# A change to a kernel

A Trainium2 kernel in Tile for eight cores. Each change is traced through the code before it is run; then its result is given, and at the end why.

## The inputs

From the reference program:

~~~python
kernel_name = 'mk_macaron_d1_jaxref_r8_068b1b'
_drawn_inputs = setup_float32
def setup_float32(seed: int=0):
    np.random.seed(seed)
    _w = jnp.asarray
    def _L0_attn_setup():
        import jax, jax.numpy as jnp
        import numpy as np
        HEADS = 16
        PHI = (1.0 + np.sqrt(5.0)) / 2.0
        def phi_bias(L):
            pos = jnp.arange(L, dtype=jnp.float32) * PHI % 1.0
            dist = jnp.abs(pos[:, None] - pos[None, :])
            return jnp.log(jnp.exp(-dist) + 1e-08)
        key = jax.random.key(0)
        k1, k2, k3, k4 = jax.random.split(key, 4)
        B, L, D = (2, 256, 128)
        x = jax.random.normal(k1, (B, L, D), dtype=jnp.float32)
        w_qkv = jax.random.normal(k2, (D, 3 * D), dtype=jnp.float32) * D ** (-0.5)
        w_proj = jax.random.normal(k3, (D, D), dtype=jnp.float32) * D ** (-0.5)
        b_proj = jax.random.normal(k4, (D,), dtype=jnp.float32) * 0.01
        return {'x': x, 'w_qkv': w_qkv, 'w_proj': w_proj, 'b_proj': b_proj}
    _L0_attn_in = _L0_attn_setup()
    def _L0_ffn_setup():
        import jax, jax.numpy as jnp
        import numpy as np
        DIM = 128
        HIDDEN = 512
        E = 8
        B, S = (2, 512)
        key = jax.random.key(0)
        ks = jax.random.split(key, 8)
        sd = 1.0 / np.sqrt(DIM)
        sh = 1.0 / np.sqrt(HIDDEN)
        return {'x': jax.random.normal(ks[0], (B, S, DIM), dtype=jnp.float32), 'router_w': jax.random.uniform(ks[1], (DIM, E), jnp.float32, -sd, sd), 'router_b': jax.random.uniform(ks[2], (E,), jnp.float32, -sd, sd), 'w1': jax.random.uniform(ks[3], (E, DIM, 2 * HIDDEN), jnp.float32, -sd, sd), 'b1': jax.random.uniform(ks[4], (E, 2 * HIDDEN), jnp.float32, -sd, sd), 'w2': jax.random.uniform(ks[5], (E, HIDDEN, DIM), jnp.float32, -sh, sh), 'b2': jax.random.uniform(ks[6], (E, DIM), jnp.float32, -sh, sh)}
    _L0_ffn_in = _L0_ffn_setup()
    _d = {'L0_attn_x': _L0_attn_in['x'], 'L0_attn_w_qkv': _L0_attn_in['w_qkv'], 'L0_attn_w_proj': _L0_attn_in['w_proj'], 'L0_attn_b_proj': _L0_attn_in['b_proj'], 'L0_ffn_router_w': _L0_ffn_in['router_w'], 'L0_ffn_router_b': _L0_ffn_in['router_b'], 'L0_ffn_w1': _L0_ffn_in['w1'], 'L0_ffn_b1': _L0_ffn_in['b1'], 'L0_ffn_w2': _L0_ffn_in['w2'], 'L0_ffn_b2': _L0_ffn_in['b2']}
    _x0 = _d['L0_attn_x']
    _d['L0_attn_x'] = jax.random.normal(jax.random.fold_in(jax.random.key(0), 1), (4, 1024, 128), dtype=_x0.dtype)
    del _x0
    return _d
def setup_float32(seed=0):
    import zlib
    import numpy as np
    out = dict(_drawn_inputs(seed))
    spreads = {}
    factors = {'L0_attn_b_proj': 3.85, 'L0_ffn_b1': 3.219}
    for name, (base, spread) in spreads.items():
        noise = np.random.default_rng([zlib.crc32(name.encode()), seed]).standard_normal(out[name].shape)
        drawn = base * np.exp(spread * noise) if base else spread * noise
        out[name] = jnp.asarray(drawn.astype(out[name].dtype))
    for name, factor in factors.items():
        out[name] = (out[name] * factor).astype(out[name].dtype)
    return out
def setup_inputs():
    return {k: jnp.asarray(v).astype(jnp.bfloat16) for k, v in setup_float32(0).items()}
~~~

## The kernel

This version passes the check below. Lines that stand in the diff are not repeated here, as marked.

~~~python
import numpy as np
import ml_dtypes
import concourse.bass as bass
import concourse.tile as tile
from concourse import mybir
from concourse.replica_groups import get_cc_xor_peer_info
BF = mybir.dt.bfloat16
F32 = mybir.dt.float32
I32 = mybir.dt.int32
AF = mybir.ActivationFunctionType
ALU = mybir.AluOpType
AX = mybir.AxisListType
ET = mybir.EngineType
H, DH, D, L, E, HID = 16, 8, 128, 1024, 8, 512
SCALE = DH ** -0.5
EPS = 1e-5
SAFE = 60.0
G8 = [list(range(8))]
def input_shard_spec():
    return {"L0_attn_x": (("core_a", "core_b"), "hbm", None)}
def _tables():
    phi = np.float32((1.0 + np.sqrt(5.0)) / 2.0)
    pos = (np.arange(L, dtype=np.float32) * phi) % np.float32(1.0)
    w = np.exp(-np.abs(pos[:, None] - pos[None, :])) + np.float32(1e-8)
    p = np.arange(128)
    mult = np.zeros((2, 128, 8, 512), np.float32)
    qrow = np.zeros((2, 4, 128, 1024), np.float32)
    for h in range(2):
        q = np.concatenate([512 * h + 4 * p + f for f in range(4)])
        k = np.concatenate([512 * (h if kt < 4 else 1 - h) + 4 * p + kt % 4 for kt in range(8)])
        for kt in range(8):
            mult[h, :, kt, :] = w[np.ix_(k[128 * kt:128 * kt + 128], q)]
# ... lines 33 to 42 stand in the diff
    rw_in, rb_in = ins["L0_ffn_router_w"], ins["L0_ffn_router_b"]
    w1_in, b1_in, w2_in, b2_in = ins["L0_ffn_w1"], ins["L0_ffn_b1"], ins["L0_ffn_w2"], ins["L0_ffn_b2"]
    wqkv_in, wp_in, bp_in = ins["L0_attn_w_qkv"], ins["L0_attn_w_proj"], ins["L0_attn_b_proj"]
    bf16 = ml_dtypes.bfloat16
    mult_np, addt_np, qrow_np = _tables()
    hd = np.arange(128)
    misc = np.zeros((128, 8 + 1 + 16 + 128), np.float32)
    misc[:, 0:8] = np.arange(8)
    misc[:, 8] = (hd % 32) == 8
    misc[:, 9:25] = (hd[:, None] // 8) == np.arange(16)[None, :]
    misc[:, 25:153] = (hd[:, None] // 8) == (hd[None, :] // 8)
    identb_d = nc.inline_tensor(np.eye(128, dtype=np.float32).astype(bf16), name="identb_d")
    misc_d = nc.inline_tensor(misc, name="misc_d")
    mult_d = nc.inline_tensor(mult_np, name="mult_d")
    addt_d = nc.inline_tensor(addt_np, name="addt_d")
    qrow_d = nc.inline_tensor(qrow_np, name="qrow_d")
    half = nc.sync.partition_id() % 2
# ... lines 60 to 66 stand in the diff
    ):
        x_sb = cp.tile([128, 4, 128], BF, name="x_sb")
        nc.sync.dma_start(x_sb[:], x_in[0, :, :].rearrange("(p f) d -> p f d", f=4))
        identb = cp.tile([128, 128], BF, name="identb")
        nc.scalar.dma_start(identb[:], identb_d[:, :])
        rwb = cp.tile([128, 8], BF, name="rwb")
        nc.scalar.dma_start(rwb[:], rw_in[:, :])
        rbb = cp.tile([128, 8], BF, name="rbb")
        nc.scalar.dma_start(rbb[:], rb_in[:].unsqueeze(0).to_broadcast([128, 8]))
        misc_sb = cp.tile([128, 153], F32, name="misc_sb")
        nc.scalar.dma_start(misc_sb[:], misc_d[:, :])
        iota8, onecol, hsel, blk = misc_sb[:, 0:8], misc_sb[:, 8:9], misc_sb[:, 9:25], misc_sb[:, 25:153]
        b1_sb = cp.tile([8, 1024], BF, name="b1_sb")
        nc.scalar.dma_start(b1_sb[:], b1_in[:, :])
        b2_sb = cp.tile([8, 128], BF, name="b2_sb")
        nc.scalar.dma_start(b2_sb[:], b2_in[:, :])
        w1_sb = [cp.tile([128, 2, 1024], BF, name=f"w1_sb{i}") for i in range(4)]
        for i in range(4):
            nc.sync.dma_start(w1_sb[i][:], w1_in[2 * i:2 * i + 2, :, :].rearrange("e d f -> d e f"))
        w2_sb = [cp.tile([128, 8, 128], BF, name=f"w2_sb{i}") for i in range(4)]
        for i in range(4):
            nc.sync.dma_start(w2_sb[i][:], w2_in[:, i * 128:(i + 1) * 128, :].rearrange("e p d -> p e d"))
        wqkv_sb = cp.tile([128, 384], BF, name="wqkv_sb")
        nc.scalar.dma_start(wqkv_sb[:], wqkv_in[:, :])
        wp_sb = cp.tile([128, 128], BF, name="wp_sb")
        nc.scalar.dma_start(wp_sb[:], wp_in[:, :])
# ... lines 93 to 103 stand in the diff
        nc.vector.tensor_copy(rwf[:], rwb[:])
        negh = cp.tile([128, 4], F32, name="negh")
        nc.vector.memset(negh[:], -0.5)
        quart = cp.tile([128, 16], F32, name="quart")
        nc.gpsimd.memset(quart[:], 0.25)
        zer = cp.tile([1, 512], BF, name="zer")
        nc.gpsimd.memset(zer[:], 0.0)
        b2x = cp.tile([8, 128], BF, name="b2x")
        nc.gpsimd.tensor_scalar(b2x[:], b2_sb[:], 2.0, None, ALU.mult)
        wq_pad = cp.tile([128, 2, 16, 32], BF, name="wq_pad")
        nc.gpsimd.memset(wq_pad[:], 0.0)
        nc.gpsimd.tensor_copy(wq_pad[:, :, :, 0:8],
                              wqkv_sb[:, 0:256].rearrange("p (s h d) -> p s h d", s=2, h=16))
        v_sb = [cp.tile([128, 2, 16, 32], BF, name=f"v_sb{i}") for i in range(4)]
        for i in range(4):
            nc.gpsimd.memset(v_sb[i][:], 0.0)
            nc.gpsimd.memset(v_sb[i][:, :, :, 8:9], 1.0)
        gp = pmm.tile([128, 512], F32, name="gp", tag="mm")
        nc.tensor.matmul(gp[:, 0:128], lhsT=wqkv_sb[:, 128:256], rhs=wqkv_sb[:, 128:256], start=True, stop=True)
        gm = cp.tile([128, 128], F32, name="gm")
        nc.vector.tensor_tensor(gm[:], gp[:, 0:128], blk, ALU.mult)
        gp2 = pmm.tile([128, 512], F32, name="gp2", tag="mm")
        nc.tensor.matmul(gp2[:, 0:128], lhsT=gm[:], rhs=gm[:], start=True, stop=True)
        g2 = cp.tile([128, 128], F32, name="g2")
        g2s = cp.tile([128, 1], F32, name="g2s")
        nc.scalar.activation(g2[:], gp2[:, 0:128], AF.Square, accum_out=g2s[:])
        gp3 = pmm.tile([128, 512], F32, name="gp3", tag="mm")
        nc.tensor.matmul(gp3[:, 0:16], lhsT=g2s[:].to_broadcast([128, 128]), rhs=hsel, start=True, stop=True)
        lam4 = cp.tile([128, 16], F32, name="lam4")
        nc.vector.tensor_copy(lam4[:], gp3[:, 0:16])
# ... lines 134 to 248 stand in the diff
                inc = 0
                for arm in tc.SwitchCoreId([ET.Pool]):
                    pi = get_cc_xor_peer_info(arm.logical, 1, node_id_4=arm.node_id_4)
                    cc.remote_dma(peer[c][:], xkT[c][:], remote_sem=recv, pid=pi.peer_pid,
# ... lines 253 to 269 stand in the diff
            nc.vector.tensor_tensor(bd[:], qn[:].rearrange("p (f h) -> p f h", f=2),
# ... lines 271 to 368 stand in the diff
                (recv,) = cc.sems
                for arm in tc.SwitchCoreId([ET.Pool]):
                    rank = arm.logical % 8
                    if rank:
                        pi = get_cc_xor_peer_info(arm.logical, rank, node_id_4=arm.node_id_4)
                        cc.remote_dma(fin[c][:, rank, :], x3[c][:].rearrange("p f d -> p (f d)"), remote_sem=recv,
                                      pid=pi.peer_pid, routing_id=pi.peer_routing_id, dma_engine_mask=pi.peer_dma_mask)
                    else:
                        inc = 0
                        cc.wait_entry_barrier(synchronizes=[fin[c][:]])
                        for r in range(1, 8):
                            src = get_cc_xor_peer_info(arm.logical ^ r, r, node_id_4=arm.node_id_4)
                            inc += bin(src.peer_dma_mask).count("1")
                        cc.wait_inc(recv, inc, acquire=[fin[c][:]])
# ... lines 383 to 404 stand in the diff
~~~

## The check

Each version is built for the chip and then run in the instruction-level simulator with its race detector on. The run must end, and the outputs must be finite and agree with the reference within bounds. A version can fail by a data race, a semaphore race, a deadlock, NaN or inf, wrong values, a read of memory that it has not written, or a refusal by the build. The simulator fills memory that was never written with NaN and refuses most reads of bytes that still belong to an earlier tile. Tile gives a tile its slot at its first write; tiles of one tag take their slots in the order in which the code first writes them, while other ready work may be reordered; a deadlock over slots is found when the kernel is built.

## Change 1, to the kernel above

~~~diff
--- before.py
+++ after.py
@@ -33,10 +33,10 @@
         for f in range(4):
             qrow[h, f] = np.log(w[np.ix_(512 * h + 4 * p + f, k)]) / np.float32(SCALE)
     mult = mult.reshape(2, 128, 8 * 512)
-    addt = np.log(mult) / np.float32(SCALE)
+    addt = (np.log(mult) / np.float32(SCALE)).reshape(2, 128, 8, 512)[:, :, :, 256:512].reshape(2, 128, 8 * 256)
     return mult.astype(ml_dtypes.bfloat16), addt.astype(ml_dtypes.bfloat16), qrow.reshape(2, 4, 128, 1024)
-def _pe_bias(c, kp, g, hp):
-    return (g + kp + hp) % 3 == 0
+def _pe_bias(c, kt, g):
+    return c == 1 and g == 3
 def kernel(tc: tile.TileContext, ins: dict, outs: list) -> None:
     nc = tc.nc
     x_in, out = ins["L0_attn_x"], outs[0]
@@ -60,7 +60,9 @@
     with (
         tc.sbuf_pool(name="const", bufs=1) as cp,
         tc.sbuf_pool(name="work", bufs=3) as wk,
-        tc.sbuf_pool(name="pbp", bufs=6) as ppool,
+        tc.sbuf_pool(name="pbp", bufs=8) as ppool,
+        tc.sbuf_pool(name="slow", bufs=1) as sp1,
+        tc.sbuf_pool(name="two", bufs=2) as wk2,
         tc.psum_pool(name="pbig", bufs=2) as pbig,
         tc.psum_pool(name="pav", bufs=1) as pav,
         tc.psum_pool(name="pmm", bufs=2) as pmm,
@@ -93,11 +95,12 @@
         bpb = cp.tile([128, 128], BF, name="bpb")
         nc.scalar.dma_start(bpb[:], bp_in[:].unsqueeze(0).to_broadcast([128, 128]))
         wmul = [cp.tile([128, 2, 512], BF, name=f"wmul{i}") for i in range(4)]
-        wadd = [cp.tile([128, 2, 512], BF, name=f"wadd{i}") for i in range(4)]
-        for i in range(4):
-            for tab, dr in ((wmul, mult_d), (wadd, addt_d)):
-                nc.sync.dma_start(tab[i][:].rearrange("p k q -> p (k q)"),
-                                  dr[bass.ds(half, 1), :, 1024 * i:1024 * (i + 1)].rearrange("o p k -> (o p) k"))
+        for i in (0, 2, 1, 3):
+            nc.sync.dma_start(wmul[i][:].rearrange("p k q -> p (k q)"),
+                              mult_d[bass.ds(half, 1), :, 1024 * i:1024 * (i + 1)].rearrange("o p k -> (o p) k"))
+        wadd = cp.tile([128, 8, 256], BF, name="wadd")
+        nc.sync.dma_start(wadd[:].rearrange("p k q -> p (k q)"),
+                          addt_d[bass.ds(half, 1), :, :].rearrange("o p k -> (o p) k"))
         identf = cp.tile([128, 128], F32, name="identf")
         nc.vector.tensor_copy(identf[:], identb[:])
         rwf = cp.tile([128, 8], F32, name="rwf")
@@ -134,115 +137,174 @@
         kap = cp.tile([128, 16], F32, name="kap")
         nc.gpsimd.tensor_tensor(kap[:], lam4[:], quart[:], ALU.pow)
         nc.gpsimd.tensor_scalar(kap[:], kap[:], SCALE * SCALE * 128.0 * 1.05, None, ALU.mult)
-        def ln_stats(xf, tag):
-            st = wk.tile([128, 6], F32, name="st_" + tag, tag="st")
-            nc.vector.bn_stats(st[:], xf)
-            mv = wk.tile([128, 2], F32, name="mv_" + tag, tag="mv")
-            nc.vector.bn_aggr(mv[:], st[:])
-            ve = wk.tile([128, 1], F32, name="ve_" + tag, tag="ve")
-            nc.vector.tensor_scalar(ve[:], mv[:, 1:2], EPS, None, ALU.add)
-            rs = wk.tile([128, 1], F32, name="rs_" + tag, tag="rs")
-            nc.gpsimd.tensor_tensor(rs[:], ve[:], negh[:, 0:1], ALU.pow)
-            return mv, rs
-        def ffn_tile(xf, dst, tag, act_evac):
-            mv, rs = ln_stats(xf, tag)
-            xn = wk.tile([128, 128], F32, name=f"xn_{tag}", tag="xn")
-            nc.vector.tensor_scalar(xn[:], xf, mv[:, 0:1], rs[:], ALU.subtract, ALU.mult)
-            xnb = wk.tile([128, 128], BF, name=f"xnb_{tag}", tag="xnb")
-            nc.gpsimd.tensor_copy(xnb[:], xn[:])
-            pt = pmm.tile([128, 512], F32, name=f"pt_{tag}", tag="mm")
-            nc.tensor.transpose(pt[:, 0:128], xn[:], identf[:])
-            xnT = wk.tile([128, 128], F32, name=f"xnT_{tag}", tag="xnT")
-            nc.vector.tensor_copy(xnT[:], pt[:, 0:128])
-            pl = pmm.tile([128, 512], F32, name=f"pl_{tag}", tag="mm")
-            nc.tensor.matmul(pl[:, 0:8], lhsT=xnT[:], rhs=rwf[:], start=True, stop=True)
-            lg = wk.tile([128, 8], F32, name=f"lg_{tag}", tag="lg")
-            nc.vector.tensor_tensor(lg[:], pl[:, 0:8], rbb[:], ALU.add)
-            mx = wk.tile([128, 8], F32, name=f"mx_{tag}", tag="mx")
-            nc.vector.max(mx[:], lg[:])
-            ix = wk.tile([128, 8], mybir.dt.uint32, name=f"ix_{tag}", tag="ix")
-            nc.vector.max_index(ix[:], mx[:], lg[:])
-            ixf = wk.tile([128, 1], F32, name=f"ixf_{tag}", tag="ixf")
-            nc.vector.tensor_copy(ixf[:], ix[:, 0:1])
-            mk = wk.tile([128, 8], F32, name=f"mk_{tag}", tag="mk")
-            nc.vector.tensor_scalar(mk[:], iota8, ixf[:], None, ALU.is_equal)
-            dg = wk.tile([128, 8, 128], BF, name=f"dg_{tag}", tag="dg")
-            for e in range(8):
-                nc.vector.tensor_scalar(dg[:, e, :], identb[:], mk[:, e:e + 1], None, ALU.mult)
-            px = pbig.tile([128, 1024], F32, name=f"px_{tag}", tag="big")
-            xm = wk.tile([128, 1024], BF, name=f"xm_{tag}", tag="xm")
+        wide = [None, 0]
+        def bank(tag):
+            if wide[0] is None:
+                t = pmm.tile([128, 512], F32, name=tag, tag="mm")
+                return t[:, :]
+            wide[1] += 1
+            m = wide[1] % 3
+            if m == 0:
+                t = pmm.tile([128, 512], F32, name=tag, tag="mm")
+                return t[:, :]
+            if m == 1:
+                wide[0] = pbig.tile([128, 1024], F32, name=tag, tag="big")
+                return wide[0][:, 0:512]
+            return wide[0][:, 512:1024]
+        def set_wide(on):
+            wide[0], wide[1] = (0 if on else None), 0
+        def rstd(mv, n, tag):
+            ve = wk.tile([128, 4], F32, name="ve_" + tag, tag="ve")
+            nc.vector.tensor_scalar(ve[:, 0:n], mv[:, 0:n, 1], EPS, None, ALU.add)
+            rs = wk.tile([128, 4], F32, name="rs_" + tag, tag="rs")
+            nc.gpsimd.tensor_tensor(rs[:, 0:n], ve[:, 0:n], negh[:, 0:n], ALU.pow)
+            return rs
+        def ln_stats(xv, n, tag):
+            st = wk.tile([128, 4, 6], F32, name="st_" + tag, tag="st")
+            mv = wk.tile([128, 4, 2], F32, name="mv_" + tag, tag="mv")
+            for i in range(n):
+                nc.vector.bn_stats(st[:, i, :], xv[:, i, :])
+            for i in range(n):
+                nc.vector.bn_aggr(mv[:, i, :], st[:, i, :])
+            return mv, rstd(mv, n, tag)
+        def copy(act, o, i):
+            if act:
+                nc.scalar.copy(o, i)
+            else:
+                nc.vector.tensor_copy(o, i)
+        def route(xv, n, tag, act, res):
+            mv, rs = ln_stats(xv, n, tag)
+            yield
+            xn = wk.tile([128, 4, 128], F32, name=f"xn_{tag}", tag="xn")
+            xnb = wk.tile([128, 4, 128], BF, name=f"xnb_{tag}", tag="xnb")
+            for i in range(n):
+                nc.vector.tensor_scalar(xn[:, i, :], xv[:, i, :], mv[:, i, 0:1], rs[:, i:i + 1],
+                                        ALU.subtract, ALU.mult)
+                nc.gpsimd.tensor_copy(xnb[:, i, :], xn[:, i, :])
+            yield
+            pt = bank(f"pt_{tag}")
+            for i in range(n):
+                nc.tensor.transpose(pt[:, i * 128:(i + 1) * 128], xn[:, i, :], identf[:])
+            xnT = wk.tile([128, 512], F32, name=f"xnT_{tag}", tag="xnT")
+            copy(act, xnT[:, 0:n * 128], pt[:, 0:n * 128])
+            yield
+            yield
+            pl = bank(f"pl_{tag}")
+            for i in range(n):
+                nc.tensor.matmul(pl[:, 8 * i:8 * i + 8], lhsT=xnT[:, i * 128:(i + 1) * 128], rhs=rwf[:],
+                                 start=True, stop=True)
+            lg = wk.tile([128, 4, 8], F32, name=f"lg_{tag}", tag="lg")
+            nc.vector.tensor_tensor(lg[:, 0:n, :], pl[:, 0:8 * n].rearrange("p (n e) -> p n e", e=8),
+                                    rbb[:].unsqueeze(1).to_broadcast([128, n, 8]), ALU.add)
+            mx = wk.tile([128, 4, 8], F32, name=f"mx_{tag}", tag="mx")
+            ix = wk.tile([128, 4, 8], mybir.dt.uint32, name=f"ix_{tag}", tag="ix")
+            for i in range(n):
+                nc.vector.max(mx[:, i, :], lg[:, i, :])
+            for i in range(n):
+                nc.vector.max_index(ix[:, i, :], mx[:, i, :], lg[:, i, :])
+            ixf = wk.tile([128, 4], F32, name=f"ixf_{tag}", tag="ixf")
+            nc.vector.tensor_copy(ixf[:, 0:n], ix[:, 0:n, 0])
+            mk = wk.tile([128, 4, 8], F32, name=f"mk_{tag}", tag="mk")
+            nc.vector.tensor_tensor(mk[:, 0:n, :], iota8.unsqueeze(1).to_broadcast([128, n, 8]),
+                                    ixf[:, 0:n].unsqueeze(2).to_broadcast([128, n, 8]), ALU.is_equal)
+            yield
+            dg = wk2.tile([128, 4, 8, 128], BF, name=f"dg_{tag}", tag="dg")
+            for i in range(n):
+                for e in range(8):
+                    eng = nc.vector if act else nc.gpsimd
+                    eng.tensor_scalar(dg[:, i, e, :], identb[:], mk[:, i, e:e + 1], None, ALU.mult)
+            yield
+            pm = bank(f"pm_{tag}")
+            for i in range(n):
+                nc.tensor.transpose(pm[0:8, i * 128:(i + 1) * 128], mk[:, i, :], identf[:])
+            mkT = wk.tile([8, 512], BF, name=f"mkT_{tag}", tag="mkT")
+            nc.vector.tensor_copy(mkT[:, 0:n * 128], pm[0:8, 0:n * 128])
+            res.append((xnb, dg, mkT))
+            yield
+        def ffn(rt, o, xv, dst, tag, act):
+            xnb, dg, mkT = rt
+            xm = wk2.tile([128, 8, 256], BF, name=f"xm_{tag}", tag="xm")
             for i in range(2):
-                nc.tensor.matmul(px[:, 512 * i:512 * i + 512], lhsT=xnb[:],
-                                 rhs=dg[:, 4 * i:4 * i + 4, :].rearrange("p e t -> p (e t)"), start=True, stop=True)
-            nc.vector.tensor_copy(xm[:, 0:512], px[:, 0:512])
-            if act_evac:
-                nc.scalar.copy(xm[:, 512:1024], px[:, 512:1024])
-            else:
-                nc.vector.tensor_copy(xm[:, 512:1024], px[:, 512:1024])
-            pm = pmm.tile([128, 512], F32, name=f"pm_{tag}", tag="mm")
-            nc.tensor.transpose(pm[0:8, 0:128], mk[:], identf[:])
-            mkT = wk.tile([8, 128], BF, name=f"mkT_{tag}", tag="mkT")
-            nc.vector.tensor_copy(mkT[:], pm[0:8, 0:128])
-            ph = pbig.tile([128, 1024], F32, name=f"ph_{tag}", tag="big")
-            for i in (1, 0):
-                hs = slice(512 * i, 512 * i + 512)
-                nc.tensor.matmul(ph[:, hs], lhsT=mkT[:], rhs=b1_sb[:, hs], start=True, stop=False)
+                for q in range(2):
+                    px = bank(f"px_{tag}{i}{q}")
+                    nc.tensor.matmul(px, lhsT=xnb[:, o + i, :],
+                                     rhs=dg[:, o + i, 4 * q:4 * q + 4, :].rearrange("p e t -> p (e t)"),
+                                     start=True, stop=True)
+                    copy(act and q, xm[:, 4 * q:4 * q + 4, 128 * i:128 * i + 128],
+                         px.rearrange("p (e t) -> p e t", e=4))
+                    yield
+            uT = wk.tile([128, 4, 256], BF, name=f"uT_{tag}", tag="uT")
+            mt = mkT[:, 128 * o:128 * o + 256]
+            for hc in range(4):
+                ph = bank(f"ph_{tag}{hc}")
+                for s_ in (1, 0):
+                    cs = slice(512 * s_ + 128 * hc, 512 * s_ + 128 * hc + 128)
+                    po_ = ph[:, 256 * s_:256 * s_ + 256]
+                    nc.tensor.matmul(po_, lhsT=b1_sb[:, cs], rhs=mt, start=True, stop=False)
+                    for e in range(8):
+                        nc.tensor.matmul(po_, lhsT=w1_sb[e // 2][:, e % 2, cs], rhs=xm[:, e, :],
+                                         start=False, stop=e == 7)
+                        if e % 4 == 3:
+                            if e == 7 and s_ == 0:
+                                th = wk.tile([128, 256], BF, name=f"th_{tag}{hc}", tag="th")
+                                nc.scalar.activation(th[:], ph[:, 256:512], AF.Tanh, scale=0.5)
+                                nc.vector.scalar_tensor_tensor(uT[:, hc, :], th[:], 1.0, ph[:, 0:256],
+                                                               ALU.add, ALU.mult)
+                            yield
+            for i in range(2):
+                ym = wk.tile([128, 1024], BF, name=f"ym_{tag}{i}", tag="ym")
+                for q in range(2):
+                    hs = slice(512 * q, 512 * q + 512)
+                    py = bank(f"py_{tag}{i}{q}")
+                    for hc in range(4):
+                        nc.tensor.matmul(py, lhsT=uT[:, hc, 128 * i:128 * i + 128],
+                                         rhs=w2_sb[hc][:, 4 * q:4 * q + 4, :].rearrange("p e d -> p (e d)"),
+                                         start=hc == 0, stop=hc == 3)
+                        if hc == 1:
+                            yield
+                    copy(act and q, ym[:, hs], py)
+                    yield
+                if i == 0:
+                    ym0 = ym
+            for i in range(2):
+                yy = (ym0, ym)[i]
+                po = bank(f"po_{tag}{i}")
+                nc.tensor.matmul(po[:, 0:128], lhsT=mkT[:, 128 * (o + i):128 * (o + i) + 128], rhs=b2x[:],
+                                 start=True, stop=False)
                 for e in range(8):
-                    nc.tensor.matmul(ph[:, hs], lhsT=xm[:, 128 * e:128 * e + 128], rhs=w1_sb[e // 2][:, e % 2, hs],
+                    nc.tensor.matmul(po[:, 0:128], lhsT=dg[:, o + i, e, :], rhs=yy[:, 128 * e:128 * e + 128],
                                      start=False, stop=e == 7)
-            th = wk.tile([128, 512], BF, name=f"th_{tag}", tag="th")
-            nc.scalar.activation(th[:], ph[:, 512:1024], AF.Tanh, scale=0.5)
-            u = wk.tile([128, 512], BF, name=f"u_{tag}", tag="u")
-            nc.vector.scalar_tensor_tensor(u[:], th[:], 1.0, ph[:, 0:512], ALU.add, ALU.mult)
-            pu = pmm.tile([128, 1024], BF, name=f"pu_{tag}", tag="mm")
-            for hc in range(4):
-                nc.tensor.transpose(pu[:, hc * 128:(hc + 1) * 128], u[:, hc * 128:(hc + 1) * 128], identb[:])
-            uT = wk.tile([128, 512], BF, name=f"uT_{tag}", tag="uT")
-            nc.vector.tensor_copy(uT[:], pu[:, 0:512])
-            py = pbig.tile([128, 1024], F32, name=f"py_{tag}", tag="big")
-            ym = wk.tile([128, 1024], BF, name=f"ym_{tag}", tag="ym")
-            for i in range(2):
-                hs = slice(512 * i, 512 * i + 512)
-                for hc in range(4):
-                    nc.tensor.matmul(py[:, hs], lhsT=uT[:, hc * 128:(hc + 1) * 128],
-                                     rhs=w2_sb[hc][:, 4 * i:4 * i + 4, :].rearrange("p e d -> p (e d)"),
-                                     start=hc == 0, stop=hc == 3)
-                if i and act_evac:
-                    nc.scalar.copy(ym[:, hs], py[:, hs])
-                else:
-                    nc.vector.tensor_copy(ym[:, hs], py[:, hs])
-            po = pmm.tile([128, 512], F32, name=f"po_{tag}", tag="mm")
-            nc.tensor.matmul(po[:, 0:128], lhsT=mkT[:], rhs=b2x[:], start=True, stop=False)
-            for e in range(8):
-                nc.tensor.matmul(po[:, 0:128], lhsT=dg[:, e, :], rhs=ym[:, 128 * e:128 * e + 128], start=False, stop=e == 7)
-            nc.vector.scalar_tensor_tensor(dst, po[:, 0:128], 0.25, xf, ALU.mult, ALU.add)
-        x1 = cp.tile([128, 4, 128], F32, name="x1")
-        x1b = cp.tile([128, 4, 128], F32, name="x1b")
+                nc.vector.scalar_tensor_tensor(dst[:, i, :], po[:, 0:128], 0.25, xv[:, o + i, :], ALU.mult, ALU.add)
+                yield
+        x1 = [cp.tile([128, 2, 128], F32, name=f"x1_{c}") for c in range(2)]
+        x1b = [cp.tile([128, 2, 128], F32, name=f"x1b{c}") for c in range(2)]
         xkT = [cp.tile([128, 256], BF, name=f"xkT{c}") for c in range(2)]
         peer = [cp.tile([128, 256], BF, name=f"peer{c}") for c in range(2)]
         qT = [cp.tile([128, 4, 256], BF, name=f"qT{c}") for c in range(2)]
         kT = [cp.tile([128, 4, 256], BF, name=f"kT{i}") for i in range(4)]
+        flags = [cp.tile([1, 1], I32, name=f"flag{c}") for c in range(2)]
         def keys_values(i, xx):
             pk = pbig.tile([128, 4, 256], F32, name=f"pk{i}", tag="big")
             for g in range(4):
                 nc.tensor.matmul(pk[:, g, :], lhsT=wq_pad[:, 1, 4 * g:4 * g + 4, :].rearrange("p h d -> p (h d)"),
                                  rhs=xx[:], start=True, stop=True)
             nc.vector.tensor_scalar(kT[i][:], pk[:], onecol, None, ALU.add)
-            pv = pmm.tile([128, 512], F32, name=f"pv{i}", tag="mm")
+            pv = bank(f"pv{i}")
             for f in range(2):
                 nc.tensor.matmul(pv[:, f * 128:(f + 1) * 128], lhsT=xx[:, f * 128:(f + 1) * 128],
                                  rhs=wqkv_sb[:, 256:384], start=True, stop=True)
-            nc.vector.tensor_copy(v_sb[i][:, :, :, 0:8],
-                                  pv[:, 0:256].rearrange("p (f h d) -> p f h d", f=2, h=16))
+            nc.scalar.copy(v_sb[i][:, :, :, 0:8], pv[:, 0:256].rearrange("p (f h d) -> p f h d", f=2, h=16))
         def qkv(c):
+            mv, rs = ln_stats(x1[c], 2, f"m{c}")
+            yield
+            xn2 = wk.tile([128, 2, 128], BF, name=f"xn2_{c}", tag="xn2")
+            for f in range(2):
+                nc.vector.tensor_scalar(xn2[:, f, :], x1[c][:, f, :], mv[:, f, 0:1], rs[:, f:f + 1],
+                                        ALU.subtract, ALU.mult)
+            yield
             pk = pmm.tile([128, 1024], BF, name=f"pkx{c}", tag="mm")
             for f in range(2):
-                xf = x1[:, 2 * c + f, :]
-                mv, rs = ln_stats(xf, f"m{c}{f}")
-                xn2 = wk.tile([128, 128], BF, name=f"xn2_{c}{f}", tag="xn2")
-                nc.vector.tensor_scalar(xn2[:], xf, mv[:, 0:1], rs[:], ALU.subtract, ALU.mult)
-                nc.tensor.transpose(pk[:, f * 128:(f + 1) * 128], xn2[:], identb[:])
-                nc.gpsimd.tensor_tensor(x1b[:, 2 * c + f, :], xf, bpb[:], ALU.add)
+                nc.tensor.transpose(pk[:, f * 128:(f + 1) * 128], xn2[:, f, :], identb[:])
             nc.vector.tensor_copy(xkT[c][:], pk[:, 0:256])
             with tc.collective(replica_groups=G8, shared_outs=[peer[c][:]], sems=1, stream=f"kv{c}") as cc:
                 (recv,) = cc.sems
@@ -253,17 +315,24 @@
                                   routing_id=pi.peer_routing_id, dma_engine_mask=pi.peer_dma_mask)
                     inc = bin(pi.peer_dma_mask).count("1")
                 cc.wait_inc(recv, inc, acquire=[peer[c][:]])
+            for f in range(2):
+                nc.gpsimd.tensor_tensor(x1b[c][:, f, :], x1[c][:, f, :], bpb[:], ALU.add)
+            yield
             pq = pbig.tile([128, 4, 256], F32, name=f"pq{c}", tag="big")
             for g in range(4):
                 nc.tensor.matmul(pq[:, g, :], lhsT=wq_pad[:, 0, 4 * g:4 * g + 4, :].rearrange("p h d -> p (h d)"),
                                  rhs=xkT[c][:], start=True, stop=True)
-            nc.vector.tensor_copy(qT[c][:], pq[:])
-            pb = pmm.tile([128, 512], F32, name=f"pqt{c}", tag="mm")
+            nc.scalar.copy(qT[c][:], pq[:])
+            yield
+            pb = bank(f"pqt{c}")
             for f in range(2):
                 nc.tensor.matmul(pb[:, f * 128:(f + 1) * 128], lhsT=xkT[c][:, f * 128:(f + 1) * 128],
                                  rhs=wqkv_sb[:, 0:128], start=True, stop=True)
             sq = wk.tile([128, 256], F32, name=f"sq{c}", tag="sq")
             nc.scalar.activation(sq[:], pb[:, 0:256], AF.Square)
+            yield
+            keys_values(c, xkT[c])
+            yield
             qn = wk.tile([128, 32], F32, name=f"qn{c}", tag="qn")
             nc.vector.tensor_reduce(qn[:], sq[:].rearrange("p (h d) -> p h d", d=8), AX.X, ALU.add)
             bd = wk.tile([128, 2, 16], F32, name=f"bd{c}", tag="bd")
@@ -271,98 +340,117 @@
                                     kap[:].unsqueeze(1).to_broadcast([128, 2, 16]), ALU.mult)
             bm = wk.tile([128, 1], F32, name=f"bm{c}", tag="bm")
             nc.vector.tensor_reduce(bm[:], bd[:].rearrange("p f h -> p (f h)"), AX.X, ALU.max)
-            pbm = pmm.tile([128, 512], F32, name=f"pbm{c}", tag="mm")
+            yield
+            pbm = bank(f"pbm{c}")
             nc.tensor.transpose(pbm[0:1, 0:128], bm[:], identf[:])
             b1m = wk.tile([1, 1], F32, name=f"b1m{c}", tag="b1m")
             nc.vector.tensor_reduce(b1m[:], pbm[0:1, 0:128], AX.X, ALU.max)
-            flag = cp.tile([1, 1], I32, name=f"flag{c}")
-            nc.vector.tensor_scalar(flag[:], b1m[:], SAFE * SAFE, None, ALU.is_gt)
-            keys_values(c, xkT[c])
+            nc.vector.tensor_scalar(flags[c][:], b1m[:], SAFE * SAFE, None, ALU.is_gt)
+            yield
             keys_values(2 + c, peer[c])
-            return flag
-        def true_max(c):
+            yield
+        def load_flag(c):
+            return nc.values_load(flags[c][0:1, 0:1], engines=[ET.PE, ET.DVE, ET.SP, ET.Activation], min_val=0,
+                                  max_val=1,
+                                  skip_runtime_bounds_check_because="the flag is the result of a comparison")
+        def true_max(c, kps, tag):
             for f in range(2):
-                bq = wk.tile([128, 1024], F32, name=f"bq{c}{f}", tag="bq")
+                bq = sp1.tile([128, 1024], F32, name=f"bq{tag}{f}", tag="bq")
                 nc.sync.dma_start(bq[:], qrow_d[bass.ds(half, 1), 2 * c + f, :, :].rearrange("o p k -> (o p) k"))
-                mp = wk.tile([128, 16, 32], BF, name=f"mp{c}{f}", tag="mp")
+                mp = sp1.tile([128, 16, 32], BF, name=f"mp{tag}{f}", tag="mp")
                 nc.vector.memset(mp[:], 0.0)
-                ms = wk.tile([128, 16], F32, name=f"ms{c}{f}", tag="ms")
+                ms = wk.tile([128, 16], F32, name=f"ms{tag}{f}", tag="ms")
+                n = len(kps)
                 for h in range(16):
                     g, r = h // 4, 32 * (h % 4)
-                    sx = pbig.tile([128, 1024], F32, name=f"sx{c}{f}{h}", tag="big")
-                    for i in range(4):
+                    sx = pbig.tile([128, 1024], F32, name=f"sx{tag}{f}{h}", tag="big")
+                    sj = sp1.tile([128, 1024], F32, name=f"sj{tag}{f}{h}", tag="sj")
+                    for i, kp in enumerate(kps):
                         nc.tensor.matmul(sx[:, 256 * i:256 * i + 256], lhsT=qT[c][r:r + 32, g, 128 * f:128 * f + 128],
-                                         rhs=kT[i][r:r + 32, g, :], start=True, stop=True, tile_position=(r, 0))
-                    sj = wk.tile([128, 1024], F32, name=f"sj{c}{f}{h}", tag="sj")
-                    nc.vector.tensor_tensor(sj[:], sx[:], bq[:], ALU.add)
-                    nc.vector.tensor_reduce(ms[:, h:h + 1], sj[:], AX.X, ALU.max)
+                                         rhs=kT[kp][r:r + 32, g, :], start=True, stop=True, tile_position=(r, 0))
+                        nc.vector.tensor_tensor(sj[:, 256 * i:256 * i + 256], sx[:, 256 * i:256 * i + 256],
+                                                bq[:, 256 * kp:256 * kp + 256], ALU.add)
+                    nc.vector.tensor_reduce(ms[:, h:h + 1], sj[:, 0:256 * n], AX.X, ALU.max)
                 nc.vector.tensor_scalar(mp[:, :, 8], ms[:], -1.0, None, ALU.mult)
                 for g in range(4):
-                    pz = pmm.tile([128, 1024], BF, name=f"pz{c}{f}{g}", tag="mm")
+                    pz = pmm.tile([128, 1024], BF, name=f"pz{tag}{f}{g}", tag="mm")
                     nc.tensor.transpose(pz[:, 0:128], mp[:, 4 * g:4 * g + 4, :].rearrange("p h d -> p (h d)"), identb[:])
                     nc.vector.tensor_tensor(qT[c][:, g, 128 * f:128 * f + 128], qT[c][:, g, 128 * f:128 * f + 128],
                                             pz[:, 0:128], ALU.add)
-        def attention(c):
+        def zero_av(c):
             po = pav.tile([128, 4, 256], F32, name=f"poa{c}", tag="av")
+            clear_av(po)
+            return po
+        def clear_av(po):
             for i in range(2):
                 nc.tensor.matmul(po[:, 2 * i:2 * i + 2, :].rearrange("p g q -> p (g q)"), lhsT=zer[:, 0:128],
                                  rhs=zer[:], start=True, stop=False, skip_group_check=True)
-            kps = (0, 2, 1, 3)
+        def attention(c, kps, po, last, tag):
+            def av(kt, g, pb):
+                for j in range(4):
+                    nc.tensor.matmul(po[32 * j:32 * j + 32, g, :], lhsT=v_sb[kt // 2][:, kt % 2, 4 * g + j, :],
+                                     rhs=pb[:, j, :], start=False, stop=last and kt == 2 * kps[-1] + 1,
+                                     tile_position=(0, 32 * j), skip_group_check=True)
+            pend = []
             for kp in kps:
-                for g in range(4):
-                    for hp in range(2):
-                        t = f"{c}{kp}{g}{hp}"
-                        pe = _pe_bias(c, kp, g, hp)
-                        sc = pbig.tile([128, 2, 2, 256], F32, name="sc" + t, tag="big")
-                        for j in range(2):
-                            if pe:
-                                nc.tensor.matmul(sc[:, j, :, :], lhsT=identb[:],
-                                                 rhs=wadd[kp][:, :, 256 * c:256 * c + 256], start=True, stop=True)
-                        for k2 in range(2):
+                for k2 in range(2):
+                    kt = 2 * kp + k2
+                    for g in range(4):
+                        t = f"{tag}{kt}{g}"
+                        pe = _pe_bias(c, kt, g)
+                        sc = pbig.tile([128, 4, 256], F32, name="sc" + t, tag="big")
+                        if pe:
                             for j in range(2):
-                                r = 64 * hp + 32 * j
-                                nc.tensor.matmul(sc[:, j, k2, :], lhsT=kT[kp][r:r + 32, g, 128 * k2:128 * k2 + 128],
-                                                 rhs=qT[c][r:r + 32, g, :], start=not pe, stop=True,
-                                                 tile_position=(r, 0), skip_group_check=pe)
-                        pb = ppool.tile([128, 2, 2, 256], BF, name="pb" + t, tag="pb")
+                                nc.tensor.matmul(sc[:, 2 * j:2 * j + 2, :], lhsT=identb[:],
+                                                 rhs=wadd[:, kt, :].unsqueeze(1).to_broadcast([128, 2, 256]),
+                                                 start=True, stop=True)
+                        for j in (0, 2, 1, 3):
+                            nc.tensor.matmul(sc[:, j, :], lhsT=kT[kp][32 * j:32 * j + 32, g, 128 * k2:128 * k2 + 128],
+                                             rhs=qT[c][32 * j:32 * j + 32, g, :], start=not pe, stop=True,
+                                             tile_position=(32 * j, 0), skip_group_check=pe)
+                        pb = ppool.tile([128, 4, 256], BF, name="pb" + t, tag="pb")
                         nc.scalar.activation(pb[:], sc[:], AF.Exp, scale=SCALE)
                         if not pe:
                             nc.vector.tensor_tensor(
-                                pb[:], pb[:], wmul[kp][:, :, 256 * c:256 * c + 256].unsqueeze(1).to_broadcast(
-                                    [128, 2, 2, 256]), ALU.mult)
-                        for k2 in range(2):
-                            for j in range(2):
-                                r = 64 * hp + 32 * j
-                                nc.tensor.matmul(po[r:r + 32, g, :], lhsT=v_sb[kp][:, k2, 4 * g + 2 * hp + j, :],
-                                                 rhs=pb[:, j, k2, :], start=False, stop=kp == kps[-1] and k2 == 1,
-                                                 tile_position=(0, r), skip_group_check=True)
-            avs = wk.tile([128, 4, 256], F32, name=f"avs{c}", tag="avs")
-            nc.vector.tensor_copy(avs[:], po[:])
-            return avs
-        x2 = cp.tile([128, 4, 128], F32, name="x2")
+                                pb[:], pb[:], wmul[kp][:, k2, 256 * c:256 * c + 256].unsqueeze(1).to_broadcast(
+                                    [128, 4, 256]), ALU.mult)
+                        pend.append((kt, g, pb))
+                        if len(pend) > 2:
+                            av(*pend.pop(0))
+                        yield
+            for p in pend:
+                av(*p)
+        x2 = [cp.tile([128, 2, 128], F32, name=f"x2_{c}") for c in range(2)]
         x3 = [cp.tile([128, 2, 128], BF, name=f"x3_{c}") for c in range(2)]
         fin = [cp.tile([128, 8, 256], BF, name=f"fin{c}") for c in range(2)]
         for c in range(2):
             nc.gpsimd.memset(fin[c][:], 0.0)
-        def project(c, avs):
+        def project(c, po, act):
+            avs = wk2.tile([128, 4, 256], F32, name=f"avs{c}", tag="avs")
+            copy(act, avs[:, 0:2, :], po[:, 0:2, :])
+            copy(False, avs[:, 2:4, :], po[:, 2:4, :])
+            yield
             for i in range(2):
                 f = 2 * c + i
-                pn = pmm.tile([128, 512], F32, name=f"pn{f}", tag="mm")
+                pn = bank(f"pn{f}")
                 for g in range(4):
                     nc.tensor.transpose(pn[:, g * 128:(g + 1) * 128], avs[:, g, i * 128:(i + 1) * 128], identf[:])
-                pnv = pn[:].rearrange("p (h d) -> p h d", h=16)
+                pnv = pn.rearrange("p (h d) -> p h d", h=16)
                 rd = wk.tile([128, 16], F32, name=f"rd{f}", tag="rd")
                 nc.vector.reciprocal(rd[:], pnv[:, :, 8])
                 an = wk.tile([128, 128], BF, name=f"an{f}", tag="an")
                 nc.vector.tensor_tensor(an[:].rearrange("p (h d) -> p h d", h=16), pnv[:, :, 0:8],
                                         rd[:].unsqueeze(2).to_broadcast([128, 16, 8]), ALU.mult)
+                yield
                 pa2 = pmm.tile([128, 1024], BF, name=f"pa2{f}", tag="mm")
                 nc.tensor.transpose(pa2[:, 0:128], an[:], identb[:])
                 anT = wk.tile([128, 128], BF, name=f"anT{f}", tag="anT")
                 nc.vector.tensor_copy(anT[:], pa2[:, 0:128])
-                pp_ = pmm.tile([128, 512], F32, name=f"pp{f}", tag="mm")
+                yield
+                pp_ = bank(f"pp{f}")
                 nc.tensor.matmul(pp_[:, 0:128], lhsT=anT[:], rhs=wp_sb[:], start=True, stop=True)
-                nc.vector.tensor_tensor(x2[:, f, :], pp_[:, 0:128], x1b[:, f, :], ALU.add)
+                nc.vector.tensor_tensor(x2[c][:, i, :], pp_[:, 0:128], x1b[c][:, i, :], ALU.add)
+                yield
         ov = out[:, :, :].flatten().rearrange("(r p f) -> p r f", r=8, p=128)
         def gather(c):
             with tc.collective(replica_groups=G8, shared_outs=[fin[c][:]], sems=1, stream=f"fin{c}") as cc:
@@ -383,22 +471,53 @@
             sl = slice(256 * c, 256 * c + 256)
             nc.scalar.dma_start(ov[:, 0, sl], x3[c][:].rearrange("p f d -> p (f d)"))
             nc.sync.dma_start(ov[:, 1:8, sl], fin[c][:, 1:8, :])
-        flags = []
-        for c in range(2):
-            for i in range(2):
-                f = 2 * c + i
-                ffn_tile(x_sb[:, f, :], x1[:, f, :], f"a{f}", True)
-            flags.append(qkv(c))
-        avs = [None, None]
-        for c in range(2):
-            unsafe = nc.values_load(flags[c][0:1, 0:1], engines=[ET.PE, ET.DVE, ET.SP], min_val=0, max_val=1,
-                                    skip_runtime_bounds_check_because="the flag is the result of a comparison")
-            with tc.If(unsafe > 0):
-                true_max(c)
-        for c in range(2):
-            avs[c] = attention(c)
-            project(c, avs[c])
-            for i in range(2):
-                f = 2 * c + i
-                ffn_tile(x2[:, f, :], x3[c][:, i, :], f"b{f}", c == 1)
-            gather(c)
+        def drain(gen):
+            for _ in gen:
+                pass
+        def merge(main, filler, n):
+            merge_some(main, filler, n)
+            drain(filler)
+        def merge_some(main, filler, n):
+            acc = 0.0
+            for _ in main:
+                acc += n
+                while acc >= 1:
+                    next(filler, None)
+                    acc -= 1
+        def chain(*gens):
+            for gen in gens:
+                yield from gen
+        def second(c, act):
+            rt = []
+            yield from route(x2[c], 2, f"b{c}", act, rt)
+            yield from ffn(rt[0], 0, x2[c], x3[c], f"b{c}", act)
+        set_wide(True)
+        rt = []
+        drain(route(x_sb, 4, "a", True, rt))
+        drain(ffn(rt[0], 0, x_sb, x1[0], "a0", True))
+        set_wide(False)
+        f1 = ffn(rt[0], 2, x_sb, x1[1], "a1", True)
+        merge_some(qkv(0), f1, 1.5)
+        u0 = load_flag(0)
+        with tc.If(u0 > 0):
+            true_max(0, (0, 2), "e")
+        po0 = zero_av(0)
+        merge(attention(0, (0, 2), po0, False, "e"), f1, 2)
+        drain(qkv(1))
+        u1 = load_flag(1)
+        with tc.If(u0 > 0):
+            true_max(0, (0, 2, 1, 3), "f")
+            clear_av(po0)
+            drain(attention(0, (0, 2), po0, False, "f"))
+        with tc.If(u1 > 0):
+            true_max(1, (0, 2, 1, 3), "g")
+        drain(attention(0, (1, 3), po0, True, "l"))
+        pr = project(0, po0, False)
+        next(pr)
+        po1 = zero_av(1)
+        merge(attention(1, (0, 2, 1, 3), po1, True, "m"), chain(pr, second(0, False)), 2)
+        gather(0)
+        set_wide(True)
+        drain(project(1, po1, True))
+        drain(second(1, True))
+        gather(1)
~~~

### Trace

1. Hunks in order.
- `_tables`: `addt` keeps queries 256:512, giving [2,128,2048]; `_pe_bias` becomes `c == 1 and g == 3`.
- Pools: `pbp` 8, new `slow` (1) and `two` (2). PSUM pools unchanged.
- `wadd`: one [128,8,256] tile.
- `bank()` hands out `mm` tiles or halves of `big` tiles; `route` and `ffn` become generators with hidden units on partitions.
- `x1`, `x1b`, `x2` become lists. `qkv` yields; `flags` are allocated ahead; `load_flag` adds Activation.
- `true_max` takes a key list. `attention` puts four heads of one key tile in `sc` [128,4,256] and delays `av`.
- `project` yields. The driver merges generators and has three `If` blocks.

2. Space. Constants: about 85.5 KB. `work`: about 14.0 KB × 3 = 42 KB. `pbp`: 8 × 2048 = 16.4 KB. `slow`: 4096+1024+4096 = 9.2 KB. `two`: (8192+4096+4096) × 2 = 32.8 KB. The total, about 186 KB, is below 208 KiB. PSUM: 4 + 2 + 2 = 8 banks. It fits.

3. Tables. Column block i of `mult` is kt 2i and 2i+1, as `wmul[kp][:, k2, 256*c:...]` reads it. `wadd[:, kt, :]` holds only the c=1 queries; can c=0 read it? `_pe_bias` is false for c=0. Closed.

4. `bank()`. After `set_wide(True)`, `wide[0]` is 0 and the count 0. Calls give m=1 (new `big`, first half), m=2 (second half), m=0 (`mm`), m=1 (new `big`). Each half is 512 fp32, one bank. Each result is consumed before the next call in the sequential wide phases, so a third `big` tile waits only on earlier readers. `f1` first runs after `set_wide(False)`.

5. `ffn`. `px` is [d, (e t)] and lands in `xm[:, 4q:4q+4, 128i:...]`. `ph` for hc=0: s_=1 writes columns 256:512 (gate, hidden 512:640) and stops at e=7; then s_=0 starts in columns 0:256 of the same bank. Does that start destroy the gate? The Trainium skill's PSUM page says it clears bits over the bank, not data, and the gate group is finished. Tanh reads 256:512 and the product reads 0:256. For o=2, `mt` is `mkT[:, 256:512]`, which `route` wrote with n=4. `py` and `po` use matching token slices. Closed.

6. `route`, n=2. `mv`, `rs`, `lg` and `mk` are written for i=0,1 and read only up to n. The `dg` tiles are a, b0, b1 over two slots; `a` is last read by `f1`, before b1. The Pool `tensor_scalar` has only SBUF operands. No unwritten read.

7. Merge and slots. `qkv(0)` yields 9 times, so `f1` advances 13: four for `px`, four each for hc=0 and 1, and one into hc=2. Its `ph` stays open across the first `If`. Can `pz` starve? In code order `ph` holds one `mm` slot, but the work that finishes it does not depend on the `If` and may be reordered ahead of it, and each `pz` is written, read and released before the next. The open group lies in another bank. Main PSUM tiles in `qkv` are consumed before their yields. Closed.

8. Flags and maximum. `flags[0]` is written before `load_flag(0)`. When `u0` is set, "e" subtracts the maximum over kp 0 and 2 through row 8. Then "f" computes the maximum of s − m_e over all keys and adds its negative, giving the full maximum. `clear_av(po0)` restarts both banks, and `attention` "f" repeats kp 0 and 2. `bq[:, 256*kp:...]` matches the key order. Activation is used inside this `If` and has loaded the register. The values are consistent.

9. `po`. kps (0,2) never stop; (1,3) stops at kt=7. `next(pr)` copies all of `po0` into `avs` before `zero_av(1)` takes the sole `av` slot. The four `av` matmuls use column tiles 0, 32, 64, 96 in separate partition quadrants. `pend` holds at most three `pb` tiles out of eight. Closed.

10. `sc`. One head's slice is 256 × 4 = 1024 bytes, so heads 0 and 1 fill bank A and heads 2 and 3 bank B. The new lines are `for j in (0, 2, 1, 3): nc.tensor.matmul(sc[:, j, :], lhsT=kT[kp][32 * j:32 * j + 32, ...` with `tile_position=(32 * j, 0)`. First trip (kt=0, g=0): row tile 0 → A, 64 → B, 32 → A, 96 → B. A middle trip and the last (kt=7) repeat this.

11. The removed version wrote `sc[:, j, k2, :]` with `r = 64 * hp + 32 * j`. There j=0 filled bank A from a single row tile and j=1 filled bank B from a single other one. That one-row-tile-per-bank arrangement is gone.

12. Are row tiles 0 and 32 ordered in bank A? All four matmuls write 128 partitions, so every quadrant is shared. The Trainium skill's tensor engine page says matmuls in different row groups run concurrently, starting about 4 ns apart. A 256-column matmul streams for over 100 ns, so the one matmul between j=0 and j=1 does not separate them. Its PSUM page says different row tiles must not write one bank at the same time, and that two such writes raise `PSUM_COLLISION`. Queue order does not help across row tiles, and Tile adds no wait there. Heads 2 and 3 repeat it in bank B.

13. Does the bias case (c=1, g=3) avoid it? The full-array `identb` matmul comes first, but the four row-tile matmuls follow it in the same order. `true_max` keeps one row tile per `sx`. The fault is confined to `attention`.

14. Collectives. The `kv` exchange and `gather` keep their waits. `x1b` moves behind the wait on Pool and needs only `x1` and `bpb`. `fin` is cleared before either `gather`. Nothing new arises.

15. Weighing. Arithmetic, space, slots and initialisation close. One fault remains: concurrent row tiles write one PSUM bank, first met at the first `attention(0, ...)` trip and on every trip after. The remaining doubt is whether the simulator runs row tiles concurrently and reports it. If it runs them serially, the values are right and the version passes. The forecast is a PSUM bank conflict.

Verdict before the run: it fails with a data race (chance of passing: 45 in 100).

### Result

The version failed with a data race.

~~~text
concourse.bass_interp.WorkerRaceCondition: Worker process crashed during simulation: 7 (exit code 1), 8 (exit code 1)
Worker 7 raised bass_rust.PsumBankConflict: PSUM bank conflict (core 6): PE WRITE(sce00_1381) and the earlier PE WRITE(sce00_1381) both use PSUM bank 2, partitions 0-31, and nothing orders them: the earlier instruction is PE instruction #399 and engine PE is only synchronized with PE instructions through #397. PSUM collision: two Tensor Engine matmuls from different row tiles (stationary operands at SBUF partitions 0 and 32, tiling mode 32x128) write the same PSUM bank quadrant (partitions 0-127 and 0-127) without ordering. The PE array runs different row tiles of one tiling mode concurrently; [cut]
Prior Instruction I-1382 :  PE Matmult wait:S[DVE_88]>=197 out=[dt.float32@sce00_1381_set:[[1024, 128], [1, 256]]] in=[dt.bfloat16@qT0_217_set:[[1024, 32], [1, 256]], dt.bfloat16@kT0_219_set:[[1024, 32], [1, 128]]] start_tensor_calc=True stop_tensor_calc=True tile_size=(32, 128) tile_position=(0, 0) ldweights=False  layer=timed_kernel
Current Instruction I-1384 :  PE Matmult out=[dt.float32@sce00_1381_set+256:[[1024, 128], [1, 256]]] in=[dt.bfloat16@qT0_217_set+32768:[[1024, 32], [1, 256]], dt.bfloat16@kT0_219_set+32768:[[1024, 32], [1, 128]]] start_tensor_calc=True stop_tensor_calc=True tile_size=(32, 128) tile_position=(32, 0) ldweights=False  layer=timed_kernel
Prior Instruction Traceback:
File "kernel.py", line 505, in kernel
merge(attention(0, (0, 2), po0, False, "e"), f1, 2)
File "kernel.py", line 478, in merge
merge_some(main, filler, n)
File "kernel.py", line 482, in merge_some
for _ in main:
File "kernel.py", line 408, in attention
nc.tensor.matmul(sc[:, j
~~~

## Trying a fix

Step 12 found this fault. PE instructions I-1382 and I-1384 write `sce00_1381` at offsets 0 and 256, both in PSUM bank 2, from row tiles 0 and 32. A repair must give each bank of `sc` one row tile: two heads, each over two key tiles.

~~~diff
--- before.py
+++ after.py
@@ -387,33 +387,36 @@
                                  rhs=zer[:], start=True, stop=False, skip_group_check=True)
         def attention(c, kps, po, last, tag):
-            def av(kt, g, pb):
-                for j in range(4):
-                    nc.tensor.matmul(po[32 * j:32 * j + 32, g, :], lhsT=v_sb[kt // 2][:, kt % 2, 4 * g + j, :],
-                                     rhs=pb[:, j, :], start=False, stop=last and kt == 2 * kps[-1] + 1,
-                                     tile_position=(0, 32 * j), skip_group_check=True)
+            def av(kp, g, hp, pb):
+                for k2 in range(2):
+                    for j in range(2):
+                        r = 64 * hp + 32 * j
+                        nc.tensor.matmul(po[r:r + 32, g, :], lhsT=v_sb[kp][:, k2, 4 * g + 2 * hp + j, :],
+                                         rhs=pb[:, j, k2, :], start=False,
+                                         stop=last and kp == kps[-1] and k2 == 1,
+                                         tile_position=(0, r), skip_group_check=True)
             pend = []
             for kp in kps:
-                for k2 in range(2):
-                    kt = 2 * kp + k2
-                    for g in range(4):
-                        t = f"{tag}{kt}{g}"
-                        pe = _pe_bias(c, kt, g)
-                        sc = pbig.tile([128, 4, 256], F32, name="sc" + t, tag="big")
+                for g in range(4):
+                    for hp in range(2):
+                        t = f"{tag}{kp}{g}{hp}"
+                        pe = _pe_bias(c, kp, g)
+                        sc = pbig.tile([128, 2, 2, 256], F32, name="sc" + t, tag="big")
                         if pe:
                             for j in range(2):
-                                nc.tensor.matmul(sc[:, 2 * j:2 * j + 2, :], lhsT=identb[:],
-                                                 rhs=wadd[:, kt, :].unsqueeze(1).to_broadcast([128, 2, 256]),
-                                                 start=True, stop=True)
-                        for j in (0, 2, 1, 3):
-                            nc.tensor.matmul(sc[:, j, :], lhsT=kT[kp][32 * j:32 * j + 32, g, 128 * k2:128 * k2 + 128],
-                                             rhs=qT[c][32 * j:32 * j + 32, g, :], start=not pe, stop=True,
-                                             tile_position=(32 * j, 0), skip_group_check=pe)
-                        pb = ppool.tile([128, 4, 256], BF, name="pb" + t, tag="pb")
+                                nc.tensor.matmul(sc[:, j, :, :], lhsT=identb[:],
+                                                 rhs=wadd[:, 2 * kp:2 * kp + 2, :], start=True, stop=True)
+                        for k2 in range(2):
+                            for j in range(2):
+                                r = 64 * hp + 32 * j
+                                nc.tensor.matmul(sc[:, j, k2, :], lhsT=kT[kp][r:r + 32, g, 128 * k2:128 * k2 + 128],
+                                                 rhs=qT[c][r:r + 32, g, :], start=not pe, stop=True,
+                                                 tile_position=(r, 0), skip_group_check=pe)
+                        pb = ppool.tile([128, 2, 2, 256], BF, name="pb" + t, tag="pb")
                         nc.scalar.activation(pb[:], sc[:], AF.Exp, scale=SCALE)
                         if not pe:
                             nc.vector.tensor_tensor(
-                                pb[:], pb[:], wmul[kp][:, k2, 256 * c:256 * c + 256].unsqueeze(1).to_broadcast(
-                                    [128, 4, 256]), ALU.mult)
-                        pend.append((kt, g, pb))
+                                pb[:], pb[:], wmul[kp][:, :, 256 * c:256 * c + 256].unsqueeze(1).to_broadcast(
+                                    [128, 2, 2, 256]), ALU.mult)
+                        pend.append((kp, g, hp, pb))
                         if len(pend) > 2:
                             av(*pend.pop(0))
~~~

Each `j` of `sc` now fills one 2048-byte bank from the single row tile `64 * hp + 32 * j`, the layout of the passing kernel. The bytes of `sc` and `pb` stay the same, and each `kp` still gives eight yields, so the merging keeps its pace. The delayed `av` covers both key tiles and stops each head once. The remaining risk is a fault in the merged schedule or the collectives that the early stop hid. Chance of passing: 85 in 100.

The patched version passed the check.

The pass confirms that one row tile per bank of `sc` removes the conflict, and that no second fault was hidden behind it under this check; the patched version was not run on a chip. The patch cures the fault. The "must" above is too strict: two row tiles may write one bank if their writes are ordered by synchronization. The patch gives up the change's grouping of four heads of one key tile in `sc`. Spreading the four heads over two `big` tiles would also separate the row tiles, but would occupy both slots.

## Why change 1 failed

The deciding rule is in both the message and the Trainium skill's PSUM page: different row tiles of one tiling mode run concurrently and must not write one bank × quadrant unordered. Before the change, `sc[:, j, k2, :]` with `r = 64 * hp + 32 * j` protected these lines, because both key tiles of one head filled its bank.

A chip would be harmed too: that page measured `PSUM_COLLISION`, error 1004, for such writes at four or more fp32 columns, and these have 256.

The trace in hindsight. Steps 10 to 12 decided it. Step 14 is false in "`x1b` moves behind the wait on Pool". `cc.wait_inc(recv, inc, acquire=[peer[c][:]])` has no `block_collective=True`, so it executes nothing and holds no engine. The `x1b` adds follow it in the text but wait for no count from the peer. Step 15's doubt, whether the simulator treats row tiles as concurrent and reports them, is settled: it does. The recounts of space, of 9 yields giving 13 filler advances, and of at most three pending `pb` tiles hold, and the patched version keeps all three.

To carry over. When a change regroups row-tiled matmuls in a PSUM tile, compute which bank each slice falls in and check that no bank quadrant receives unordered writes from two row tiles of one tiling mode. Issuing another bank's matmul between them is not ordering.
